# A change to a kernel

A Trainium2 kernel in raw Bass. Each change is traced through the code before it is run; then its result is given, and at the end why.

## The inputs

The reference program's inputs, by name, type and shape:

~~~text
x: float32 [8, 100, 256]
ctx_2048: float32 [8, 1444, 256]
mask_1xSxS2_ff0: float32 [1, 100, 1444]
g_xattn: float32 [2]
g_ffn: float32 [2]
L0_xattn_Wq: float32 [256, 2048]
L0_xattn_bq: float32 [2048]
L0_xattn_Wk: float32 [256, 512]
L0_xattn_bk: float32 [512]
L0_xattn_Wv: float32 [256, 512]
L0_xattn_bv: float32 [512]
L0_xattn_Wo: float32 [2048, 256]
L0_xattn_qn_w: float32 [128]
L0_xattn_kn_w: float32 [128]
L0_ffn_gate_weight: float32 [8, 256]
L0_ffn_wi: float32 [8, 256, 1024]
L0_ffn_wo: float32 [8, 1024, 256]
L1_xattn_Wq: float32 [256, 256]
L1_xattn_bq: float32 [256]
L1_xattn_Wkv: float32 [256, 512]
L1_xattn_bkv: float32 [512]
L1_xattn_Wp: float32 [256, 256]
L1_xattn_bp: float32 [256]
L1_ffn_Wr: float32 [8, 256]
L1_ffn_Wg: float32 [8, 176, 256]
L1_ffn_Wu: float32 [8, 176, 256]
L1_ffn_Wd: float32 [8, 256, 176]
L1_ffn_Wsg: float32 [352, 256]
L1_ffn_Wsu: float32 [352, 256]
L1_ffn_Wsd: float32 [256, 352]
~~~

## The kernel

This version passes the check below. Parts that the changes do not touch are left out, as marked.

~~~python
from contextlib import ExitStack
import itertools
import numpy as np
import concourse.bass as bass
from concourse import mybir
F32 = mybir.dt.float32
BF16 = mybir.dt.bfloat16
I16 = mybir.dt.int16
I32 = mybir.dt.int32
ALU = mybir.AluOpType
ACT = mybir.ActivationFunctionType
AX = mybir.AxisListType
P = 128
BANK = 512
B = 8
S = 100
T = B * S
NT = -(-T // P)
TR = T - (NT - 1) * P
SE = 1444
D = 256
DC = D // P
# ... lines 23 to 25 left out
ROUND = 12582912.0
class Space:
    def __init__(self, nc, ctx, stage):
        self.nc, self.ctx, self.stage, self.sems = nc, ctx, stage, []
        ctx.callback(self.release)
    def release(self):
        if self.sems:
            self.nc.clear_and_free_semaphores(self.sems)
            self.nc.all_engine_barrier()
    def sb(self, name, shape, dt=F32):
        return self.ctx.enter_context(self.nc.sbuf_tensor(f"{self.stage}_{name}", shape, dt))
    def ps(self, name, shape, dt=F32):
        return self.ctx.enter_context(self.nc.psum_tensor(f"{self.stage}_{name}", shape, dt))
    def sem(self, name):
        self.sems.append(self.nc.alloc_semaphore(f"{self.stage}_{name}"))
        return self.sems[-1]
class Chain:
    def __init__(self, eng, sem, base=0):
        self.eng, self.sem, self.base, self.n = eng, sem, base, 0
    def __call__(self, ins):
        self.n += 1
        ins.then_inc(self.sem, 1)
        self.eng.wait_ge(self.sem, self.base + self.n)
# ... lines 49 to 56 left out
        sp = Space(nc, ctx, "const")
        zeroed, made = sp.sem("zeroed"), sp.sem("made")
        block = ctx.enter_context(nc.Block())
        @block.gpsimd
        def _(pool):
            pool.memset(ident[:, :], 0.0).then_inc(zeroed, 1)
            pool.wait_ge(zeroed, 1)
            pool.affine_select(out=ident[:, :], in_=ident[:, :], compare_op=ALU.not_equal, fill=1.0, base=0,
                               pattern=[[-1, P]], channel_multiplier=1).then_inc(made, 1)
            pool.memset(ones[:, :], 1.0).then_inc(made, 1)
def layer_norm(nc, stage, ident, xres, xnT, xrow=None, x_src=None, g_src=None, gates=None, add_src=None, gate=None):
# ... lines 68 to 70 left out
        sp = Space(nc, ctx, stage)
        y = xrow if xrow is not None else sp.sb("y", [P, NT, D])
        junk = sp.sb("junk", [P, 2, D])
        add = sp.sb("add", [P, NT, D]) if add_src is not None else None
# ... lines 75 to 78 left out
        (g_in, cleared, summed, dve_own, mean_done, squared, var_done, sqrted, normed, turned, evac) = (sp.sem(n) for n in names)
        x_in = [sp.sem(f"x_in{i}") for i in range(3)]
        block = ctx.enter_context(nc.Block())
# ... lines 82 to 143 left out
        def _(pe):
            for j, (h, c) in enumerate(TURNS):
                for n in range(*HALVES[h]):
                    rows = P if n < NT - 1 else TR
                    at = (n - 4 * h) * P
                    if c == 0:
                        pe.wait_ge(normed, n + 1)
                    mm = pe.transpose(xt[j][:, at:at + rows], y[0:rows, n, c * P:(c + 1) * P],
                                      ident[0:rows, 0:rows])
                mm.then_inc(turned, 1)
NH, NKV, HD = 16, 4, 128
KC = -(-SE // P)
KR = SE - (KC - 1) * P
SOFT = float(HD) ** -0.5
def attention0(nc, ident, ones, xnT, ctxT, maskT, Wq, bq, Wk, bkT, Wv, bvT, Wo, qn_w, kn_w, out):
# ... lines 159 to 166 left out
    ORDER = (1, 2, 0)
    rows_of = lambda c: P if c < KC - 1 else KR
    rows_in = lambda n: P if n < NT - 1 else TR
    with ExitStack() as ctx:
        sp = Space(nc, ctx, "a0")
# ... lines 172 to 180 left out
        cx = sp.sb("cx", [P, 2, DC, SE])
# ... lines 182 to 191 left out
        wq = big[:, 0:4096].rearrange("p (c n) -> p c n", c=DC)
# ... lines 193 to 195 left out
        qst = sp.sb("qst", [P, 3, NH])
# ... lines 197 to 206 left out
        psum = sp.ps("banks", [P, 8, BANK])
        bank = [psum[:, i, :] for i in range(8)]
# ... lines 209 to 220 left out
        block = ctx.enter_context(nc.Block())
# ... lines 222 to 407 left out
        def _(dve):
# ... lines 409 to 481 left out
            def subtract(s):
# ... lines 483 to 527 left out
        def _(act):
# ... lines 529 to 570 left out
            def deviations(s):
# ... lines 572 to 575 left out
                act.activation(ksd[0:KR, KC - 1:KC], MB[0:KR, KC - 1:KC], ACT.Sqrt, bias=eps[0:KR, :],
                               scale=1.0 / HD).then_inc(k_sd, 1)
# ... lines 578 to 632 left out
def moe0(nc, ident, ones, xres, gate_col, xnT, xrow, gateT, wi, wo):
    HC = I0 // P
    W4 = 4 * CAP
    NS = 4
    with ExitStack() as ctx:
        sp = Space(nc, ctx, "m0")
        gw = sp.sb("gw", [P, DC, E0])
        before = sp.sb("before", [P, P])
# ... lines 641 to 652 left out
        psum = sp.ps("banks", [P, 8, BANK])
        bank = [psum[:, i, :] for i in range(8)]
# ... lines 655 to 660 left out
        w_in = [sp.sem(f"w_in{j}") for j in range(NS)]
        block = ctx.enter_context(nc.Block())
# ... lines 663 to 665 left out
        def _(pool):
            pool.memset(before[:, :], 1.0).then_inc(pool_own, 1)
            pool.iota(slot_no[:, :], [[1, CAP]], 0, 0, allow_small_or_imprecise_dtypes=True).then_inc(set_up, 1)
            pool.iota(index_weight[:, :, :], [[0, NT], [-1, E0]], E0, 0,
                      allow_small_or_imprecise_dtypes=True).then_inc(set_up, 1)
            pool.memset(gate[:, 0], 0.0).then_inc(set_up, 1)
            pool.wait_ge(pool_own, 1)
            pool.affine_select(out=before[:, :], in_=before[:, :], compare_op=ALU.is_gt, fill=0.0, base=0,
                               pattern=[[1, P]], channel_multiplier=-1).then_inc(set_up, 1)
        @block.sync
        def _(sync):
            sync.dma_start(gw[:, :, :], gateT.rearrange("(c p) e -> p c e", p=P)).then_inc(loaded, 16)
            for i in range(0, E0 // NS):
                for j in range(NS):
                    sync.wait_ge(e_ready, NS * i + j + 1)
                    sync.dma_start(wi_t[:, j, :, :],
                                   wi[NS * i + j].rearrange("(c p) n -> p c n", p=P)).then_inc(w_in[j], 16)
                    sync.dma_start(wo_t[:, j, :, :],
                                   wo[NS * i + j].rearrange("(c p) n -> p c n", p=P)).then_inc(w_in[j], 16)
        @block.vector
        def _(dve):
# ... lines 687 to 733 left out
        def _(act):
# ... lines 735 to 745 left out
        def _(pe):
# ... lines 747 to 813 left out
NROUT = E1 * F1 // P
NCH1 = -(-(E1 * F1 + FS1) // P)
TH = T // 2
def moe1(nc, ident, xres, gate_col, xnT, WrT, Wgu, Wd, out):
    ORDER = list(range(NROUT, NCH1)) + list(range(NROUT))
# ... lines 819 to 823 left out
    rows_of = lambda n: P if n < NT - 1 else TR
    with ExitStack() as ctx:
        sp = Space(nc, ctx, "m1")
# ... lines 827 to 841 left out
        psum = sp.ps("banks", [P, 8, BANK])
        bank = [psum[:, i, :] for i in range(8)]
# ... lines 844 to 850 left out
        block = ctx.enter_context(nc.Block())
        @block.gpsimd
        def _(pool):
# ... lines 854 to 869 left out
        def _(sync):
            sync.dma_start(gw[:, :, :], WrT.rearrange("(c p) e -> p c e", p=P)).then_inc(loaded, 16)
            for c in ORDER:
                sync.dma_start(wgu[:, c], Wgu[c]).then_inc(wgu_in[c], 16)
            sync.dma_start(wd[:, :, :], Wd.rearrange("c p d -> p c d")).then_inc(wd_in, 16)
            for n in range(NT):
                sync.wait_ge(o_done, n + 1)
                sync.dma_start(out[n * P:n * P + rows_of(n), :], res[0:rows_of(n), n, :]).then_inc(stored, 16)
            sync.wait_ge(stored, 16 * NT)
        @block.scalar
        def _(act):
# ... lines 881 to 894 left out
        def _(dve):
# ... lines 896 to 907 left out
            for i, (c, half) in enumerate(STEPS):
                to = gu[:, c, half * TH:(half + 1) * TH]
# ... lines 910 to 923 left out
        def _(pe):
# ... lines 925 to 967 left out
H1, HD1 = 16, 16
F16 = mybir.dt.float16
U8 = mybir.dt.uint8
NR = 4
RK = B * SE // NR
CH = 2 * -(-RK // (2 * P))
CR = (RK - (CH - 2) * P) // 2
# ... lines 975 to 1151 stand in the diff
            mm.then_inc(vt_ready, 1)
            pe.wait_ge(vd_done, 1)
            for k in range(DC):
                mm = pe.matmul(xps[:, 1, k * P:(k + 1) * P], ones[:, :], vdiag[:, k, :], start=True, stop=True)
# ... lines 1156 to 1187 stand in the diff
                act.copy(vint[:, j % 2].rearrange("p h c d -> p c h d"),
                         vi[:, j % 2].rearrange("p c (h d) -> p c h d", h=H1)).then_inc(v_done, 1)
        @block.vector
        def _(dve):
            own = Chain(dve, own_)
# ... lines 1193 to 1226 stand in the diff
                    dve.wait_ge(split, t - 1)
                dve.tensor_tensor(by_head(kh), by_head(kq), scale(1), ALU.mult).then_inc(khat_done, 1)
                if t and t % 3 == 0:
                    magnitudes(t - 1)
            magnitudes(NU - 1)
# ... lines 1232 to 1349 stand in the diff
    UW = (3 * BANK, RK - 3 * BANK)
    UAT = (0, 3 * BANK)
    NU = 2 * NR
    VLAG = 2 * NU + 2
# ... lines 1354 to 1368 left out
    with ExitStack() as ctx:
        sp = Space(nc, ctx, "a1")
        kb = sp.sb("kb", [P, 2, RK], F16)
        vb = sp.sb("vb", [P, 2, NR * CH, HD1], BF16)
        qb = sp.sb("qb", [P, 2, NR, T], F16)
# ... lines 1374 to 1383 stand in the diff
        pt = sp.sb("pt", [P, NR, NB, 2, P], BF16)
        mx = sp.sb("mx", [P, 2, NU])
        nb = sp.sb("nb", [P, 2])
        sums = sp.sb("sums", [P, 3, QT1, NR])
        osc = sp.sb("osc", [P, 2, QT1])
        ao = sp.sb("ao", [P, NT, C])
        wp = sp.sb("wp", [P, DC, D])
        aoT = sc[:, 0, 0:DC * T].rearrange("p (c t) -> p c t", c=DC)
# ... lines 1392 to 1403 stand in the diff
        pt_in = [sp.sem(f"pt_in{g}") for g in range(NR)]
        block = ctx.enter_context(nc.Block())
        rng = lambda g: slice(32 * g, 32 * g + 32)
        def from_one(eng, sem, value):
            if value > 0:
                eng.wait_ge(sem, value)
        @block.sync
# ... lines 1411 to 1417 stand in the diff
                    sync.dma_start(qb[rng(g), par, g, :], q_dram[h]).then_inc(kv_in[par], 16)
                sync.dma_start(vb[:, par].rearrange("p c d -> p (c d)"),
                               v_dram[h].rearrange("p c d -> p (c d)")).then_inc(kv_in[par], 16)
# ... lines 1421 to 1427 stand in the diff
                    sync.wait_ge(pv_done, NR * left_at[lt - 1] + g + 1)
                sync.dma_start(vl[:, :, g * CH:(g + 1) * CH, :].rearrange("p h c d -> p h (c d)"),
                               v_dram[4 * lt:4 * lt + 4, :, g * CH:(g + 1) * CH, :].rearrange("h p c d -> p h (c d)")
                               ).then_inc(vl_in, 16)
            def turn(t, g):
                wait_apart(sync, exp_done, NR * t + g + 1, passed)
                if t:
                    wait_apart(sync, conv_done, NR * (t - 1) + g + 1, passed)
                sync.dma_start_transpose(pp[:, g], pi[:, g, :].bitcast(I16)).then_inc(pt_in[g], 16)
            left_loads = {}
            for lt in range(NLEFT):
                begin = left_at[lt - 1] + 4 if lt else 2
# ... lines 1440 to 1452 stand in the diff
            sync.wait_ge(set_up, 1)
            for t in range(NTILE):
                for g in range(NR):
                    turn(t, g)
                kind, h, qt = order[t]
                if kind == "main" and qt == 1 and h + 1 < H1:
                    if t >= 2:
                        wait_apart(sync, pv_done, NR * (t - 1), passed)
                    head(h + 1)
                if t in left_loads:
                    load, lt, g = left_loads[t]
                    load(lt, g)
        @block.gpsimd
        def _(pool):
            pool.memset(qb[:, 1], 0.0).then_inc(q_cleared[1], 1)
            pool.memset(pi[:, :, RK:], 0).then_inc(set_up, 1)
            for t in range(NTILE):
                for g in range(NR):
                    wait_apart(pool, pt_in[g], 16 * (t + 1), passed)
                    if t:
                        wait_apart(pool, pv_done, NR * (t - 1) + g + 1, passed)
                    pool.tensor_scalar(pt[:, g], pp[:, g].bitcast(U8).rearrange("p b (q s) -> p b s q", s=2),
                                       1.0, 0.0, ALU.mult, ALU.add).then_inc(conv_done, 1)
        @block.scalar
        def _(act):
            for t in range(NTILE):
                j = group_at[t]
                act.wait_ge(bias_done, t + 1)
                if j >= 3:
                    act.wait_ge(o_own, 2 * j - 5)
                for g in range(NR):
                    if t:
                        wait_apart(act, pt_in[g], 16 * t, passed)
                    act.activation(pi[:, g, 0:RK], sc[:, (NR * t + g) % NPAIR, :], ACT.Exp,
                                   bias=nb[:, t % 2:t % 2 + 1], scale=1.0,
                                   accum_out=sums[:, j % 3, order[t][2], g:g + 1]).then_inc(exp_done, 1)
# ... lines 1489 to 1497 stand in the diff
            def bias(t):
                dve.wait_ge(max_found, t + 1)
                if t >= 2:
                    dve.wait_ge(exp_done, NR * (t - 1))
                dve.tensor_scalar(nb[:, t % 2:t % 2 + 1], top[:, t % 2:t % 2 + 1], -1.0, LN255,
                                  ALU.mult, ALU.add).then_inc(bias_done, 1)
            def sum_up(j):
                dve.tensor_reduce(osc[:, 0, 0:groups[j][3]], sums[:, j % 3, 0:groups[j][3], :], AX.X, ALU.add).then_inc(o_own, 1)
# ... lines 1506 to 1508 left out
            def outputs(j):
                kind, h, first, count = groups[j]
# ... lines 1511 to 1565 left out
        def _(pe):
# ... lines 1567 to 1596 left out
            def weigh(what, tile, u):
                values, to = what
# ... lines 1599 to 1650 left out
                                   start=(c == 0), stop=(c == DC - 1))
                mm.then_inc(res_ready, 1)
def build_program(nc, a, out):
    def dram(name, shape, dt=F32):
# ... lines 1655 to 1664 stand in the diff
        constants(nc, ident, ones)
        xres, gates = sp.sb("xres", [P, NT, D]), sp.sb("gates", [P, 4])
        g_src = [a[n][0:1, i:i + 1] for i in range(2) for n in ("g_xattn", "g_ffn")]
        layer_norm(nc, "ln0", ident, xres, xnT, x_src=a["x"], g_src=g_src, gates=gates)
        attention0(nc, ident, ones, xnT, a["ctxT"], a["maskT"], a["Wq0"], a["bq0"], a["Wk0"], a["bk0T"], a["Wv0"],
                   a["bv0T"], a["Wo0"], a["qn_w"], a["kn_w"], add0.rearrange("(b s) d -> b s d", b=B))
        with nc.sbuf_tensor("all_xrow", [P, NT, D], F32) as xrow:
# ... lines 1672 to 1680 stand in the diff
    row = lambda v: v.reshape(1, -1)
    col = lambda v: v.reshape(-1, 1)
    pad = np.zeros((NCH1 * P - E1 * F1 - FS1, D), np.float32)
    rows = lambda routed, shared: np.concatenate([routed.reshape(E1 * F1, D), shared, pad]).reshape(NCH1, P, D)
# ... lines 1685 to 1711 left out
~~~

## The check

Each version is built for the chip and then run in the instruction-level simulator with its race detector on. The run must end, and the outputs must be finite and agree with the reference within bounds. A version can fail by a data race, a semaphore race, a deadlock, NaN or inf, wrong values, a read of memory that it has not written, or a refusal by the build. The simulator fills memory that was never written with NaN and refuses most reads of bytes that still belong to an earlier tile.

## Change 1, to the kernel above

~~~diff
--- before.py
+++ after.py
@@ -975,177 +975,197 @@
 NM = -(-RK // BANK)
 LW = RK - (NM - 1) * BANK
 LN255 = float(np.log(255.0))
+QSCALE = float(HD1) ** -0.5
 QT1 = T // P
 NMAIN = H1 * QT1
 NLEFT = H1 // 4
 NTILE = NMAIN + NLEFT
-def kv1(nc, ident, ones, ctxT, Wkv, bkv, k_dram, v_dram, sv_dram):
+def kvq1(nc, ident, ones, xres, gate_col, bp, xnT, Wq, bq, ctxT, Wkv, bkv, sq, svc, q_dram, k_dram, v_dram):
     NPAIR = CH // 2
     NU = NR * NPAIR
     assert NPAIR == 2 * NM
     rows_in = lambda t: P if t % NPAIR < NPAIR - 1 else CR
-    def keys_of(u, c):
-        at = 2 * u * P
-        return slice(at + c * P, at + (c + 1) * P) if u < NPAIR - 1 else slice(at + c, RK, 2)
+    keys_in = lambda t: (2, P) if t % NPAIR < NPAIR - 1 else (1, 2 * CR)
+    def key_block(u, c):
+        at = 2 * u * P + c * P
+        return slice(at, min(at + P, RK))
+    def value_block(u, c):
+        return slice(2 * u * P + c, min(2 * (u + 1) * P, RK), 2)
     C = H1 * HD1
-    NPIECE, ON_POOL = 8, (6, 7)
+    NPIECE = 8
     PC = NR * CH // NPIECE
-    ORDER = (0, 1, 6, 2, 3, 4, 7, 5)
+    NS = 4
     with ExitStack() as ctx:
         sp = Space(nc, ctx, "kv")
         w = sp.sb("w", [P, DC, 2 * C])
         bias = sp.sb("bias", [P, 2 * C])
-        brest = sp.sb("brest", [P, 2, C])
-        bsplit = sp.sb("bsplit", [P, C], BF16)
+        brest = sp.sb("brest", [P, 2, 2 * C])
+        bsplit = sp.sb("bsplit", [P, 2 * C], BF16)
+        wq = sp.sb("wq", [P, DC, C])
+        qbias = sp.sb("qbias", [P, C])
+        bpb = sp.sb("bpb", [P, D])
         ones16 = sp.sb("ones16", [P, P], BF16)
         cx = sp.sb("ctx", [P, DC, RK])
         vrow = sp.sb("vrow", [P, NR * CH, C])
-        vraw = sp.sb("vraw", [P, 2, 2, C])
         vi = sp.sb("vi", [P, 2, PC, C], I16)
-        vint = sp.sb("vint", [P, 4, H1, PC, HD1], BF16)
+        vint = sp.sb("vint", [P, 2, H1, PC, HD1], BF16)
         ki = sp.sb("ki", [P, 2, 2 * C], I16)
         kst = sp.sb("kst", [P, 2, 3, 2 * H1])
         khat = sp.sb("khat", [P, 2, 2 * C])
-        ksplit = sp.sb("ksplit", [P, 2, 2, H1, 2, HD1], F16)
-        kT = sp.sb("kT", [P, 2, 4, BANK], F16)
+        ksplit = sp.sb("ksplit", [P, NS, 4, 2, 4, 2, HD1], F16)
+        kT = sp.sb("kT", [P, NS, 4, 2 * P], F16)
         vabs = sp.sb("vabs", [P, 2, C])
-        vcol = sp.sb("vcol", [P, DC, 3])
+        vcol = sp.sb("vcol", [P, DC, 2])
+        later = vrow[:, 3 * CH:4 * CH, :].rearrange("p c n -> p (c n)")
+        q = later[:, 0:NT * C].rearrange("p (n c) -> p n c", n=NT)
+        qst = later[:, 1792:1792 + 3 * NT * H1].rearrange("p (i n h) -> p i n h", i=3, n=NT)
+        qi = later[:, 2200:2200 + NT * C // 2].bitcast(I16).rearrange("p (n c) -> p n c", n=NT)
+        qrep = later[:, 3100:3100 + NT * C].bitcast(F16).rearrange("p (n h s d) -> p n h s d", n=NT, h=H1, s=2)
+        qT = sp.sb("qT", [P, NT, 4, P], F16)
         vdiag = sp.sb("vdiag", [P, DC, P])
         vsc = sp.sb("vsc", [P, C])
-        id16 = sp.sb("id16", [P, P], F16)
-        kps = sp.ps("kp", [P, 2, 2, C])
-        vps = sp.ps("vp", [P, 2, 2, C])
-        tps = sp.ps("tp", [P, 2, 2, 4, P], F16)
+        kps = sp.ps("kp", [P, 3, 2, C])
+        vps = sp.ps("vp", [P, 3, 2, C])
         xps = sp.ps("xp", [P, 2, BANK])
-        names = ("w_in", "cx_used", "k_ready", "v_ready", "k_read", "v_evac", "v_added", "own", "khat_done",
-                 "hi_done", "split", "turned", "t_evac", "vm_ready", "vt_ready", "vd_done", "vs_ready", "vsc_done", "stored",
-                 "id_done", "v_cleared", "b_split", "vi_done", "vp_done", "vp_round", "v_done", "sv_done", "passed")
-        (w_in, cx_used, k_ready, v_ready, k_read, v_evac, v_added, own_, khat_done,
-         hi_done, split, turned, t_evac, vm_ready, vt_ready, vd_done, vs_ready, vsc_done, stored,
-         id_done, v_cleared, b_split, vi_done, vp_done, vp_round, v_done, sv_done, passed) = (sp.sem(n) for n in names)
+        names = ("w_in", "k_ready", "v_ready", "k_read", "v_evac", "own", "khat_done",
+                 "hi_done", "split", "vm_ready", "vt_ready", "vd_done", "vs_ready", "vsc_done",
+                 "v_cleared", "b_split", "vi_done", "v_done",
+                 "wq_in", "bp_in", "bp_own", "q_cleared", "q_ready", "q_evac", "q_scaled", "q_int", "q_rep", "q_turned", "q_stored")
+        (w_in, k_ready, v_ready, k_read, v_evac, own_, khat_done,
+         hi_done, split, vm_ready, vt_ready, vd_done, vs_ready, vsc_done,
+         v_cleared, b_split, vi_done, v_done,
+         wq_in, bp_in, bp_own, q_cleared, q_ready, q_evac, q_scaled, q_int, q_rep, q_turned, q_stored) = (sp.sem(n) for n in names)
         cx_in = [sp.sem(f"cx_in{m}") for m in range(NM)]
-        stored_k = [sp.sem(f"stored_k{i}") for i in range(2)]
+        turned = [sp.sem(f"turned{i}") for i in range(NS)]
+        stored_k = [sp.sem(f"stored_k{i}") for i in range(NS)]
         stored_v = [sp.sem(f"stored_v{i}") for i in range(2)]
         block = ctx.enter_context(nc.Block())
         width = [BANK] * (NM - 1) + [LW]
+        q_rows = lambda n: P if n < NT - 1 else TR
+        q_out = [(kps, vps)[n // 3][:, n % 3, 0, :] for n in range(NT - 1)] + [xps[:, 0, 0:C]]
         @block.sync
         def _(sync):
+            sync.dma_start(wq[:, :, :], Wq.rearrange("(c p) n -> p c n", p=P)).then_inc(wq_in, 16)
+            sync.dma_start(qbias[:, :], bq.to_broadcast([P, C])).then_inc(wq_in, 16)
             sync.dma_start(bias[:, :], bkv.to_broadcast([P, 2 * C])).then_inc(w_in, 16)
             sync.dma_start(w[:, :, :], Wkv.rearrange("(c p) n -> p c n", p=P)).then_inc(w_in, 16)
             def load(r, m):
                 if r:
-                    sync.wait_ge(cx_used, NM * (r - 1) + m + 1)
+                    sync.wait_ge(v_ready, NPAIR * (r - 1) + 2 * m + 2)
                 at = m * BANK
                 sync.dma_start(cx[:, :, at:at + width[m]],
                                ctxT[:, :, r * RK + at:r * RK + at + width[m]].rearrange("c p n -> p c n")
                                ).then_inc(cx_in[m], 16)
-            def store(r, m):
-                sync.wait_ge(t_evac, NPAIR * r + 2 * (m + 1))
+            def turn(t):
+                sync.wait_ge(split, t + 1)
+                if t >= NS:
+                    sync.wait_ge(stored_k[t % NS], 16 * (t // NS))
+                sync.dma_start_transpose(kT[:, t % NS].rearrange("p q (c n) -> p (q c) n", c=2),
+                                         ksplit[:, t % NS].rearrange("p q c h s d -> p (q c h s d)")
+                                         ).then_inc(turned[t % NS], 16)
+            def store(t):
+                r, u = divmod(t, NPAIR)
+                count, n = keys_in(t)
+                sync.wait_ge(turned[t % NS], 16 * (t // NS + 1))
+                sync.dma_start(k_dram[:, r, :, 2 * u * P:2 * u * P + count * n].rearrange("q p n -> p q n"),
+                               kT[:, t % NS, :, 0:count * n]).then_inc(stored_k[t % NS], 16)
+            def queries():
+                sync.wait_ge(q_scaled, 1)
                 for i in range(4):
-                    dst = k_dram.rearrange("(q i) (g r) n -> i g r q n", i=4, g=NR)
-                    dst = dst[i, r, :, :, m * BANK:m * BANK + width[m]]
-                    sync.dma_start(dst, kT[32 * i:32 * i + 32, m % 2, :, 0:width[m]]).then_inc(stored_k[m % 2], 16)
+                    sync.dma_start(sq[32 * i:32 * i + 32, NMAIN:NTILE],
+                                   qst[0:TR, 1, NT - 1, :].rearrange("t (l i) -> t i l", i=4)[:, i],
+                                   allow_slow_non_contiguous=True).then_inc(q_stored, 16)
+                sync.wait_ge(q_rep, NT)
+                sync.dma_start_transpose(qT[:, :, :, :].rearrange("p n q t -> p (n q) t"),
+                                         qrep.rearrange("p n h s d -> p (n h s d)")).then_inc(q_turned, 16)
+                sync.wait_ge(q_turned, 16)
+                for q4 in range(4):
+                    to = q_dram[4 * q4:4 * q4 + 4].rearrange("h p t -> (h p) t")
+                    sync.dma_start(to[:, 0:(NT - 1) * P].rearrange("p (n t) -> p n t", t=P), qT[:, 0:NT - 1, q4, :]
+                                   ).then_inc(q_stored, 16)
+                    sync.dma_start(to[:, (NT - 1) * P:T], qT[:, NT - 1, q4, 0:TR]).then_inc(q_stored, 16)
             for m in range(NM):
                 load(0, m)
-            for r in range(0, NR - 1):
-                for m in range(NM):
-                    store(r, m)
-                    load(r + 1, m)
-            for m in range(NM):
-                store(NR - 1, m)
-            sync.wait_ge(sv_done, 1)
-            sync.dma_start(sv_dram.rearrange("(c p) a -> p c a", p=P), vcol[:, :, 1:2],
-                           allow_slow_non_contiguous=True).then_inc(stored, 16)
-            for j in ORDER:
-                if j in ON_POOL:
-                    slot = 2 + ON_POOL.index(j)
-                    sync.wait_ge(vp_round, slot - 1)
-                else:
-                    slot = j % 2
-                    sync.wait_ge(v_done, j + 1)
+            sync.dma_start(bpb[:, :], bp.to_broadcast([P, D])).then_inc(bp_in, 16)
+            queries()
+            for t in range(NU):
+                r, u = divmod(t, NPAIR)
+                if u % 2 == 1 and r + 1 < NR:
+                    load(r + 1, u // 2)
+                turn(t)
+                if t >= 2:
+                    store(t - 2)
+            store(NU - 2)
+            store(NU - 1)
+            for j in range(NPIECE):
+                sync.wait_ge(v_done, j + 1)
                 at = slice(j * PC, (j + 1) * PC)
                 sync.dma_start(v_dram[:, :, at, :].rearrange("h p c d -> p h (c d)"),
-                               vint[:, slot].rearrange("p h c d -> p h (c d)")
-                               ).then_inc(stored if j in ON_POOL else stored_v[slot], 16)
-            sync.wait_ge(stored, 16 * (1 + len(ON_POOL)))
+                               vint[:, j % 2].rearrange("p h c d -> p h (c d)")).then_inc(stored_v[j % 2], 16)
+            sync.wait_ge(q_stored, 16 * 12)
             for i in range(2):
-                sync.wait_ge(stored_v[i], 16 * (NPIECE - len(ON_POOL)) // 2)
-            for i in range(2):
-                sync.wait_ge(stored_k[i], 16 * 4 * NR * NM // 2)
+                sync.wait_ge(stored_v[i], 16 * NPIECE // 2)
+            for i in range(NS):
+                sync.wait_ge(stored_k[i], 16 * NU // NS)
         @block.gpsimd
         def _(pool):
-            pool.tensor_copy(id16[:, :], ident[:, :]).then_inc(id_done, 1)
-            for r in range(NR):
+            pool.memset(q[:, NT - 1, :], 0.0).then_inc(q_cleared, 1)
+            for r in range(NR - 1):
                 i = pool.memset(vrow[:, (r + 1) * CH - 2:(r + 1) * CH, :], 0.0)
             i.then_inc(v_cleared, 1)
-            pool.wait_ge(w_in, 32)
-            pool.wait_ge(v_cleared, 1)
+            pool.wait_ge(bp_in, 16)
+            pool.tensor_scalar(bpb[:, :], bpb[:, :], gate_col, None, ALU.mult).then_inc(bp_own, 1)
+            pool.wait_ge(bp_own, 1)
+            pool.tensor_tensor(xres[:, :, :], xres[:, :, :], bpb[:, :].unsqueeze(1).to_broadcast([P, NT, D]),
+                               ALU.add).then_inc(bp_own, 1)
+            pool.wait_ge(q_rep, NT)
+            pool.memset(vrow[:, NR * CH - 2:NR * CH, :], 0.0).then_inc(v_cleared, 1)
             def lower(t):
-                n = rows_in(t)
-                kh = khat[0:n, t % 2, :].rearrange("p (c h d) -> p c h d", c=2, h=H1)
+                count, n = keys_in(t)
+                kh = khat[0:n, t % 2, :].rearrange("p (c q h d) -> p c q h d", c=2, q=4, h=4)
                 pool.wait_ge(hi_done, t + 1)
-                for c in range(2):
-                    i = pool.tensor_tensor(ksplit[0:n, t % 2, c, :, 1, :], kh[:, c], ksplit[0:n, t % 2, c, :, 0, :],
+                for c in range(count):
+                    i = pool.tensor_tensor(ksplit[0:n, t % NS, :, c, :, 1, :], kh[:, c], ksplit[0:n, t % NS, :, c, :, 0, :],
                                            ALU.subtract)
                 i.then_inc(split, 1)
             for t in range(NU):
-                n, at = rows_in(t), t // NPAIR * CH + 2 * (t % NPAIR)
-                pool.wait_ge(v_evac, t + 1)
-                pool.tensor_tensor(vrow[0:n, at:at + 2, :], vraw[0:n, t % 2, :, :],
-                                   bias[0:n, C:2 * C].unsqueeze(1).to_broadcast([n, 2, C]), ALU.add).then_inc(v_added, 1)
-                if t:
-                    lower(t - 1)
-            lower(NU - 1)
-            pool.wait_ge(vsc_done, 1)
-            for n, j in enumerate(ON_POOL):
-                v = vrow[:, j * PC:(j + 1) * PC, :]
-                pool.tensor_tensor(v, v, vsc[:, :].unsqueeze(1).to_broadcast([P, PC, C]), ALU.mult).then_inc(vp_done, 1)
-                pool.wait_ge(vp_done, n + 1)
-                pool.tensor_scalar(vint[:, 2 + n].rearrange("p h c d -> p c h d"),
-                                   v.rearrange("p c (h d) -> p c h d", h=H1), ROUND, ROUND, ALU.add,
-                                   ALU.subtract).then_inc(vp_round, 1)
+                lower(t)
         @block.tensor
         def _(pe):
+            pe.wait_ge(wq_in, 32)
+            for n in range(NT):
+                for k in range(DC):
+                    mm = pe.matmul(q_out[n][0:q_rows(n), :], xnT[:, k, n * P:n * P + q_rows(n)], wq[:, k, :],
+                                   start=(k == 0), stop=(k == DC - 1))
+                mm.then_inc(q_ready, 1)
             pe.wait_ge(w_in, 32)
-            pe.wait_ge(id_done, 1)
             pe.wait_ge(b_split, 1)
-            def turn(t):
-                n = rows_in(t)
-                pe.wait_ge(split, t + 1)
-                if t >= 2:
-                    pe.wait_ge(t_evac, t - 1)
-                for c in range(2):
-                    for q in range(4):
-                        mm = pe.transpose(tps[:, t % 2, c, q, 0:n],
-                                          ksplit[0:n, t % 2, c, 4 * q:4 * q + 4].rearrange("p h s d -> p (h s d)"),
-                                          id16[0:n, 0:n])
-                mm.then_inc(turned, 1)
             for t in range(NU):
                 r, u = divmod(t, NPAIR)
                 n = rows_in(t)
+                count, nk = keys_in(t)
                 if u % 2 == 0:
                     pe.wait_ge(cx_in[u // 2], 16 * (r + 1))
-                if t >= 2:
-                    pe.wait_ge(k_read, t - 1)
-                for c in range(2):
-                    pe.matmul(kps[0:n, t % 2, c, :], ones16[:, 0:n], bsplit[:, :], start=True, stop=False)
+                if t >= 3:
+                    pe.wait_ge(k_read, t - 2)
+                else:
+                    pe.wait_ge(q_evac, t + 1)
+                for c in range(count):
+                    pe.matmul(kps[0:nk, t % 3, c, :], ones16[:, 0:nk], bsplit[:, 0:C], start=True, stop=False)
                     for k in range(DC):
-                        mm = pe.matmul(kps[0:n, t % 2, c, :], cx[:, k, keys_of(u, c)], w[:, k, 0:C],
+                        mm = pe.matmul(kps[0:nk, t % 3, c, :], cx[:, k, key_block(u, c)], w[:, k, 0:C],
                                        start=False, stop=(k == DC - 1))
                 mm.then_inc(k_ready, 1)
-                if t >= 2:
-                    pe.wait_ge(v_evac, t - 1)
+                if t >= 3:
+                    pe.wait_ge(v_evac, t - 2)
+                else:
+                    pe.wait_ge(q_evac, t + 4)
                 for c in range(2):
+                    pe.matmul(vps[0:n, t % 3, c, :], ones16[:, 0:n], bsplit[:, C:2 * C], start=True, stop=False)
                     for k in range(DC):
-                        mm = pe.matmul(vps[0:n, t % 2, c, :], cx[:, k, keys_of(u, c)], w[:, k, C:2 * C],
-                                       start=(k == 0), stop=(k == DC - 1))
+                        mm = pe.matmul(vps[0:n, t % 3, c, :], cx[:, k, value_block(u, c)], w[:, k, C:2 * C],
+                                       start=False, stop=(k == DC - 1))
                 mm.then_inc(v_ready, 1)
-                if u % 2 == 1:
-                    pe.nop().then_inc(cx_used, 1)
-                if t >= 2:
-                    turn(t - 2)
-            turn(NU - 2)
-            turn(NU - 1)
             pe.wait_ge(vm_ready, 1)
             for k in range(DC):
                 mm = pe.transpose(xps[:, 0, k * P:(k + 1) * P], vabs[:, 0, k * P:(k + 1) * P], ident[:, :])
@@ -1156,32 +1176,28 @@
             mm.then_inc(vs_ready, 1)
         @block.scalar
         def _(act):
-            def out_of_psum(t):
-                n, u = rows_in(t), t % NPAIR
-                m = u // 2
-                used = NM // 2 * (t // NPAIR) + m // 2
-                if u % 2 == 0 and used:
-                    act.wait_ge(stored_k[m % 2], 16 * 4 * used)
-                act.wait_ge(turned, t + 1)
-                at = (u % 2) * 2 * P
-                act.copy(kT[:, m % 2, :, at:at + 2 * n].rearrange("p q (n c) -> p c q n", c=2),
-                         tps[:, t % 2, :, :, 0:n]).then_inc(t_evac, 1)
+            act.wait_ge(q_int, 1)
+            for n in range(NT):
+                act.copy(qrep[:, n], qi[:, n, :].rearrange("p (h d) -> p h d", h=H1).unsqueeze(2).to_broadcast([P, H1, 2, HD1])
+                         ).then_inc(q_rep, 1)
             for t in range(NU):
-                n = rows_in(t)
+                n, at = rows_in(t), t // NPAIR * CH + 2 * (t % NPAIR)
+                count, nk = keys_in(t)
                 act.wait_ge(v_ready, t + 1)
-                if t >= 2:
-                    act.wait_ge(v_added, t - 1)
-                act.copy(vraw[0:n, t % 2, :, :], vps[0:n, t % 2, :, :]).then_inc(v_evac, 1)
+                if t % NPAIR == NPAIR - 1:
+                    act.wait_ge(v_cleared, 1 if t < NU - 1 else 2)
+                if t == 3 * NPAIR:
+                    act.wait_ge(q_turned, 16)
+                    act.wait_ge(q_stored, 16 * 12)
+                act.copy(vrow[0:n, at:at + 2, :], vps[0:n, t % 3, :, :]).then_inc(v_evac, 1)
                 act.wait_ge(khat_done, t + 1)
-                if t >= 2:
-                    act.wait_ge(turned, t - 1)
-                act.copy(ksplit[0:n, t % 2, :, :, 0, :].rearrange("p c h d -> p (c h) d"),
-                         khat[0:n, t % 2, :].rearrange("p (g d) -> p g d", d=HD1)).then_inc(hi_done, 1)
-                if t >= 2:
-                    out_of_psum(t - 2)
-            out_of_psum(NU - 2)
-            out_of_psum(NU - 1)
-            for j in range(NPIECE - len(ON_POOL)):
+                if t >= NS:
+                    act.wait_ge(turned[t % NS], 16 * (t // NS))
+                for c in range(count):
+                    i = act.copy(ksplit[0:nk, t % NS, :, c, :, 0, :],
+                                 khat[0:nk, t % 2, c * C:(c + 1) * C].rearrange("p (q h d) -> p q h d", q=4, h=4))
+                i.then_inc(hi_done, 1)
+            for j in range(NPIECE):
                 act.wait_ge(vi_done, j + 1)
                 if j >= 2:
                     act.wait_ge(stored_v[j % 2], 16 * (j // 2))
@@ -1193,34 +1209,52 @@
             own(dve.memset(ones16[:, :], 1.0))
             own(dve.memset(bsplit[:, :], 0.0))
             own(dve.memset(vabs[:, 0, :], 0.0))
+            dve.wait_ge(q_cleared, 1)
+            dve.wait_ge(wq_in, 32)
+            for n in range(NT):
+                dve.wait_ge(q_ready, n + 1)
+                dve.tensor_tensor(q[0:q_rows(n), n, :], q_out[n][0:q_rows(n), :], qbias[0:q_rows(n), :],
+                                  ALU.add).then_inc(q_evac, 1)
             dve.wait_ge(w_in, 32)
-            own(dve.tensor_copy(bsplit[0:1, :], bias[0:1, 0:C]))
+            own(dve.tensor_copy(bsplit[0:1, :], bias[0:1, :]))
             for i, p in ((1, 32), (2, 64)):
-                own(dve.tensor_copy(bsplit[p:p + 1, :], bias[p:p + 1, 0:C]))
-                own(dve.tensor_tensor(brest[p:p + 1, 0, :], bias[p:p + 1, 0:C], bsplit[p:p + 1, :], ALU.subtract))
+                own(dve.tensor_copy(bsplit[p:p + 1, :], bias[p:p + 1, :]))
+                own(dve.tensor_tensor(brest[p:p + 1, 0, :], bias[p:p + 1, :], bsplit[p:p + 1, :], ALU.subtract))
                 own(dve.tensor_copy(bsplit[p:p + 1, :], brest[p:p + 1, 0, :]))
                 if i == 2:
                     own(dve.tensor_tensor(brest[p:p + 1, 1, :], brest[p:p + 1, 0, :], bsplit[p:p + 1, :], ALU.subtract))
                     own(dve.tensor_copy(bsplit[p:p + 1, :], brest[p:p + 1, 1, :]))
             dve.nop().then_inc(b_split, 1)
+            qh = q.rearrange("p n (h d) -> p n h d", h=H1)
+            dve.wait_ge(q_evac, NT)
+            own(dve.tensor_reduce(qst[:, 0], qh, AX.X, ALU.max, apply_absolute_value=True))
+            own(dve.tensor_scalar(qst[:, 1], qst[:, 0], QSCALE / 127.0, 1e-8, ALU.mult, ALU.max))
+            dve.nop().then_inc(q_scaled, 1)
+            own(dve.reciprocal(qst[:, 2], qst[:, 1]))
+            own(dve.tensor_scalar(qst[:, 2], qst[:, 2], QSCALE, None, ALU.mult))
+            dve.tensor_copy(sq[:, 0:NMAIN].rearrange("p (h n) -> p n h", h=H1), qst[:, 1, 0:QT1])
+            dve.tensor_tensor(qi.rearrange("p n (h d) -> p n h d", h=H1), qh,
+                              qst[:, 2].unsqueeze(3).to_broadcast([P, NT, H1, HD1]), ALU.mult).then_inc(q_int, 1)
             by_head = lambda ap: ap.rearrange("p (h d) -> p h d", d=HD1)
             def magnitudes(t):
                 j = t // 3
                 at = t // NPAIR * CH + 2 * (t % NPAIR)
-                dve.wait_ge(v_added, t + 1)
-                dve.wait_ge(v_cleared, 1)
+                dve.wait_ge(v_evac, t + 1)
+                if t % NPAIR == NPAIR - 1:
+                    dve.wait_ge(v_cleared, 1 if t < NU - 1 else 2)
                 own(dve.tensor_reduce(vabs[:, 1, :], vrow[:, at - 4:at + 2, :].rearrange("p c d -> p d c"), AX.X,
                                       ALU.max, apply_absolute_value=True))
                 own(dve.tensor_tensor(vabs[:, 0, :], vabs[:, 0, :], vabs[:, 1, :], ALU.max))
             for t in range(NU):
-                n, b = rows_in(t), t % 2
-                st, kh, kq = kst[0:n, b], khat[0:n, b, :], ki[0:n, b, :]
-                kp = kps[0:n, b].rearrange("p c n -> p (c n)")
-                scale = lambda i: st[:, i, :].unsqueeze(2).to_broadcast([n, 2 * H1, HD1])
+                (count, n), b = keys_in(t), t % 2
+                H = count * H1
+                st, kh, kq = kst[0:n, b], khat[0:n, b, 0:count * C], ki[0:n, b, 0:count * C]
+                kp = kps[0:n, t % 3, 0:count, :].rearrange("p c n -> p (c n)")
+                scale = lambda i: st[:, i, 0:H].unsqueeze(2).to_broadcast([n, H, HD1])
                 dve.wait_ge(k_ready, t + 1)
-                own(dve.tensor_reduce(st[:, 0, :], by_head(kp), AX.X, ALU.max, apply_absolute_value=True))
-                own(dve.tensor_scalar(st[:, 1, :], st[:, 0, :], 1.0 / 127.0, 1e-8, ALU.mult, ALU.max))
-                own(dve.reciprocal(st[:, 2, :], st[:, 1, :]))
+                own(dve.tensor_reduce(st[:, 0, 0:H], by_head(kp), AX.X, ALU.max, apply_absolute_value=True))
+                own(dve.tensor_scalar(st[:, 1, 0:H], st[:, 0, 0:H], 1.0 / 127.0, 1e-8, ALU.mult, ALU.max))
+                own(dve.reciprocal(st[:, 2, 0:H], st[:, 1, 0:H]))
                 dve.tensor_tensor(by_head(kq), by_head(kp), scale(2), ALU.mult).then_inc(k_read, 1)
                 dve.wait_ge(k_read, t + 1)
                 if t >= 2:
@@ -1232,118 +1266,20 @@
             dve.nop().then_inc(vm_ready, 1)
             dve.wait_ge(vt_ready, 1)
             own(dve.tensor_reduce(vcol[:, :, 0], xps[:, 0, 0:C].rearrange("p (k n) -> p k n", k=DC), AX.X, ALU.max))
-            own(dve.tensor_scalar(vcol[:, :, 1], vcol[:, :, 0], 1.0 / 127.0, 1e-8, ALU.mult, ALU.max))
-            dve.nop().then_inc(sv_done, 1)
-            own(dve.reciprocal(vcol[:, :, 2], vcol[:, :, 1]))
+            own(dve.tensor_scalar(svc[:, :], vcol[:, :, 0], 1.0 / 127.0, 1e-8, ALU.mult, ALU.max))
+            own(dve.reciprocal(vcol[:, :, 1], svc[:, :]))
             for k in range(DC):
-                own(dve.tensor_scalar(vdiag[:, k, :], ident[:, :], vcol[:, k, 2:3], None, ALU.mult))
+                own(dve.tensor_scalar(vdiag[:, k, :], ident[:, :], vcol[:, k, 1:2], None, ALU.mult))
             dve.nop().then_inc(vd_done, 1)
             dve.wait_ge(vs_ready, 1)
             dve.tensor_copy(vsc[:, :], xps[:, 1, 0:C]).then_inc(vsc_done, 1)
             dve.wait_ge(vsc_done, 1)
-            for j in range(NPIECE - len(ON_POOL)):
+            for j in range(NPIECE):
                 if j >= 2:
                     dve.wait_ge(v_done, j - 1)
                 dve.tensor_tensor(vi[:, j % 2], vrow[:, j * PC:(j + 1) * PC, :],
                                   vsc[:, :].unsqueeze(1).to_broadcast([P, PC, C]), ALU.mult).then_inc(vi_done, 1)
-def q1(nc, ident, xres, gate_col, bp, xnT, Wq, bq, q_dram, nsq_dram, nsql_dram):
-    C = H1 * HD1
-    scale = float(HD1) ** -0.5
-    with ExitStack() as ctx:
-        sp = Space(nc, ctx, "q1")
-        w = sp.sb("w", [P, DC, C])
-        bias = sp.sb("bias", [P, C])
-        q = sp.sb("q", [P, NT, C])
-        st = sp.sb("st", [P, 4, NT, H1])
-        nsq_t = sp.sb("nsq_t", [P, H1, QT1])
-        qrep = sp.sb("qrep", [P, NT, H1, 2, HD1], F16)
-        qT = sp.sb("qT", [P, 2, T], F16)
-        id16 = sp.sb("id16", [P, P], F16)
-        bpb = sp.sb("bpb", [P, D])
-        psum = sp.ps("qp", [P, 4, BANK])
-        tps = [sp.ps(f"tp{i}", [P, T], F16) for i in range(2)]
-        names = ("w_in", "q_ready", "own", "rep", "turned", "t_evac", "stored", "id_done", "nsq", "bp_in", "bp_own")
-        (w_in, q_ready, own_, rep, turned, t_evac, stored, id_done, nsq, bp_in, bp_own) = (
-            sp.sem(n) for n in names)
-        stored_q = [sp.sem(f"stored_q{i}") for i in range(2)]
-        block = ctx.enter_context(nc.Block())
-        rows_of = lambda n: P if n < NT - 1 else TR
-        @block.sync
-        def _(sync):
-            sync.dma_start(w[:, :, :], Wq.rearrange("(c p) n -> p c n", p=P)).then_inc(w_in, 16)
-            sync.dma_start(bias[:, :], bq.to_broadcast([P, C])).then_inc(w_in, 16)
-            sync.dma_start(bpb[:, :], bp.to_broadcast([P, D])).then_inc(bp_in, 16)
-            sync.wait_ge(nsq, 1)
-            sync.dma_start(nsq_dram, nsq_t[:, :, :].rearrange("p h n -> p (h n)")).then_inc(stored, 16)
-            sync.dma_start(nsql_dram, st[0:TR, 3, NT - 1, :]).then_inc(stored, 16)
-            for q4 in range(H1 // 4):
-                sync.wait_ge(t_evac, q4 + 1)
-                sync.dma_start(q_dram[4 * q4:4 * q4 + 4].rearrange("h p t -> (h p) t"),
-                               qT[:, q4 % 2, :]).then_inc(stored_q[q4 % 2], 16)
-            sync.wait_ge(stored, 32)
-            for i in range(2):
-                sync.wait_ge(stored_q[i], 16 * H1 // 8)
-        @block.gpsimd
-        def _(pool):
-            pool.tensor_copy(id16[:, :], ident[:, :]).then_inc(id_done, 1)
-            pool.memset(q[:, NT - 1, :], 0.0).then_inc(id_done, 1)
-            pool.wait_ge(bp_in, 16)
-            pool.tensor_scalar(bpb[:, :], bpb[:, :], gate_col, None, ALU.mult).then_inc(bp_own, 1)
-            pool.wait_ge(bp_own, 1)
-            pool.tensor_tensor(xres[:, :, :], xres[:, :, :], bpb[:, :].unsqueeze(1).to_broadcast([P, NT, D]), ALU.add)
-        @block.tensor
-        def _(pe):
-            pe.wait_ge(w_in, 32)
-            for n in range(NT):
-                rows = rows_of(n)
-                for k in range(DC):
-                    mm = pe.matmul(psum[0:rows, n // 2, (n % 2) * C:(n % 2 + 1) * C], xnT[:, k, n * P:n * P + rows],
-                                   w[:, k, :], start=(k == 0), stop=(k == DC - 1))
-                mm.then_inc(q_ready, 1)
-            pe.wait_ge(rep, 1)
-            pe.wait_ge(id_done, 2)
-            for q4 in range(H1 // 4):
-                if q4 >= 2:
-                    pe.wait_ge(t_evac, q4 - 1)
-                for n in range(NT):
-                    rows = rows_of(n)
-                    mm = pe.transpose(tps[q4 % 2][:, n * P:n * P + rows],
-                                      qrep[0:rows, n, 4 * q4:4 * q4 + 4].rearrange("p h s d -> p (h s d)"),
-                                      id16[0:rows, 0:rows])
-                mm.then_inc(turned, 1)
-        @block.scalar
-        def _(act):
-            for q4 in range(H1 // 4):
-                act.wait_ge(turned, q4 + 1)
-                if q4 >= 2:
-                    act.wait_ge(stored_q[q4 % 2], 16 * (q4 // 2))
-                act.copy(qT[:, q4 % 2, :], tps[q4 % 2][:, :]).then_inc(t_evac, 1)
-        @block.vector
-        def _(dve):
-            own = Chain(dve, own_)
-            dve.wait_ge(w_in, 32)
-            dve.wait_ge(id_done, 2)
-            for n in range(NT):
-                rows = rows_of(n)
-                if n % 2 == 0:
-                    dve.wait_ge(q_ready, min(n + 2, NT))
-                own(dve.tensor_tensor(q[0:rows, n, :], psum[0:rows, n // 2, (n % 2) * C:(n % 2 + 1) * C],
-                                      bias[0:rows, :], ALU.add))
-            qh = q[:, :, :].rearrange("p n (h d) -> p n h d", h=H1)
-            own(dve.tensor_scalar(q[:, :, :], q[:, :, :], scale, None, ALU.mult))
-            own(dve.tensor_reduce(st[:, 0], qh, AX.X, ALU.max, apply_absolute_value=True))
-            own(dve.tensor_scalar(st[:, 1], st[:, 0], 1.0 / 127.0, 1e-8, ALU.mult, ALU.max))
-            own(dve.reciprocal(st[:, 2], st[:, 1]))
-            own(dve.tensor_scalar(st[:, 3], st[:, 1], -1.0, None, ALU.mult))
-            dve.tensor_copy(nsq_t[:, :, :].rearrange("p h n -> p n h"), st[:, 3, 0:QT1]).then_inc(nsq, 1)
-            own(dve.tensor_tensor(qh, qh, st[:, 2].unsqueeze(3).to_broadcast([P, NT, H1, HD1]), ALU.mult))
-            own(dve.tensor_scalar(q[:, :, :], q[:, :, :], ROUND, ROUND, ALU.add, ALU.subtract))
-            for n in range(NT):
-                i = dve.tensor_copy(qrep[:, n], qh[:, n].unsqueeze(2).to_broadcast([P, H1, 2, HD1]))
-                own(i)
-            dve.nop().then_inc(rep, 1)
-            dve.nop().then_inc(own_, 1)
-def attention1(nc, ident, q_dram, nsq_dram, nsql_dram, k_dram, v_dram, sv_dram, Wp, xres, gate_col):
+def attention1(nc, ident, q_dram, k_dram, v_dram, sq, svc, Wp, xres, gate_col):
     C = H1 * HD1
     NPAIR = 6
     NB = CH // 2
@@ -1374,10 +1310,7 @@
         kl = sp.sb("kl", [P, 4, RK], F16)
         vl = sp.sb("vl", [P, 4, NR * CH, HD1], BF16)
         ql = sp.sb("ql", [P, H1, TR], F16)
-        nsq = sp.sb("nsq", [P, NTILE])
-        sq = sp.sb("sq", [P, NTILE])
         top = sp.sb("top", [P, 2])
-        svc = sp.sb("svc", [P, DC])
         sc = sp.sb("sc", [P, NPAIR, RK])
         pi = sp.sb("pi", [P, NR, NB * 2 * P], U8)
         pp = sp.sb("pp", [P, NR, NB, P], I16)
@@ -1392,12 +1325,12 @@
         psum = sp.ps("banks", [P, 8, BANK])
         flat = psum[:, :, :].rearrange("p b n -> p (b n)")
         OB = (6, 7)
-        names = ("nsq_in", "w_in", "kv_in0", "kv_in1", "vl_in", "a_ready", "a_done", "dve_ready", "bias_done", "exp_done",
+        names = ("w_in", "kv_in0", "kv_in1", "vl_in", "a_ready", "a_done", "bias_done", "exp_done",
                  "conv_done", "pv_done", "o_own", "o_evac", "set_up", "aot_ready", "aot_evac",
                  "res_ready", "res_done", "passed", "q_cleared0", "q_cleared1", "max_found")
-        (nsq_in, w_in, kv_in0, kv_in1, vl_in, a_ready, a_done, dve_ready, bias_done, exp_done, conv_done, pv_done, o_own, o_evac,
+        (w_in, kv_in0, kv_in1, vl_in, a_ready, a_done, bias_done, exp_done, conv_done, pv_done, o_own, o_evac,
          set_up, aot_ready, aot_evac, res_ready, res_done, passed, q_cleared0, q_cleared1, max_found) = (sp.sem(n) for n in names)
-        N_WEIGHTS, N_HEAD = 2 + NR, 16 * (2 + NR)
+        N_WEIGHTS, N_HEAD = 1 + NR, 16 * (1 + 2 * NR)
         kv_in = (kv_in0, kv_in1)
         q_cleared = (q_cleared0, q_cleared1)
         kl_in = [sp.sem(f"kl_in{g}") for g in range(NR)]
@@ -1411,7 +1344,8 @@
         def _(sync):
             def head(h):
                 par = h % 2
-                sync.dma_start(kb[:, par, :], k_dram[h]).then_inc(kv_in[par], 16)
+                for g in range(NR):
+                    sync.dma_start(kb[rng(g), par, :], k_dram[h // 4, g, rng(h % 4), :]).then_inc(kv_in[par], 16)
                 if h < 2:
                     sync.wait_ge(q_cleared[par], 1)
                 for g in range(NR):
@@ -1421,7 +1355,7 @@
             def left_keys(lt, g):
                 if lt:
                     sync.wait_ge(a_done, NU * left_at[lt - 1] + 2 * g + 2)
-                sync.dma_start(kl[rng(g), :, :], k_dram[4 * lt:4 * lt + 4, rng(g), :].rearrange("h p n -> p h n")
+                sync.dma_start(kl[rng(g), :, :], k_dram[lt, g].rearrange("(i r) n -> r i n", i=4)
                                ).then_inc(kl_in[g], 16)
             def left_values(lt, g):
                 if lt:
@@ -1440,13 +1374,6 @@
                 for n in range(2 * NR):
                     left_loads[begin + 2 * n] = (left_keys if n % 2 == 0 else left_values, lt, n // 2)
             head(0)
-            sync.dma_start(nsq[:, 0:NMAIN], nsq_dram).then_inc(nsq_in, 16)
-            for i in range(4):
-                sync.dma_start(nsq[32 * i:32 * i + 32, NMAIN:NTILE],
-                               nsql_dram.rearrange("t (l i) -> i t l", i=4)[i],
-                               allow_slow_non_contiguous=True).then_inc(nsq_in, 16)
-            sync.dma_start(svc[:, :], sv_dram.rearrange("(c p) a -> p (c a)", p=P),
-                           allow_slow_non_contiguous=True).then_inc(w_in, 16)
             for g in range(NR):
                 sync.dma_start(ql[rng(g)], q_dram[:, :, QT1 * P:T].rearrange("h p t -> p h t")).then_inc(w_in, 16)
             sync.dma_start(wp[:, :, :], Wp.rearrange("(c p) n -> p c n", p=P)).then_inc(w_in, 16)
@@ -1489,9 +1416,6 @@
         @block.vector
         def _(dve):
             dve.memset(qb[:, 0], 0.0).then_inc(q_cleared[0], 1)
-            dve.wait_ge(nsq_in, 16 * 5)
-            dve.tensor_scalar(sq[:, :], nsq[:, :], -1.0, None, ALU.mult).then_inc(dve_ready, 1)
-            dve.wait_ge(dve_ready, 1)
             def largest(t):
                 dve.wait_ge(a_done, NU * (t + 1))
                 dve.tensor_reduce(top[:, t % 2:t % 2 + 1], mx[:, t % 2, :], AX.X, ALU.max).then_inc(max_found, 1)
@@ -1655,10 +1579,8 @@
         return nc.dram_tensor(name, shape, dt, kind="Internal").ap()
     add0 = dram("add_0", (T, D))
     q_dram = dram("q_int", (H1, 2 * HD1, T), F16)
-    nsq_dram, nsql_dram = dram("q_scale", (P, NMAIN)), dram("q_scale_last", (TR, H1))
-    k_dram = dram("k_split", (H1, P, RK), F16)
+    k_dram = dram("k_split", (H1 // 4, NR, P, RK), F16)
     v_dram = dram("v_int", (H1, P, NR * CH, HD1), BF16)
-    sv_dram = dram("v_scale", (H1 * HD1, 1))
     with ExitStack() as ctx:
         sp = Space(nc, ctx, "all")
         ident, ones, xnT = sp.sb("ident", [P, P]), sp.sb("ones", [P, P]), sp.sb("xnT", [P, DC, T])
@@ -1672,9 +1594,10 @@
             layer_norm(nc, "ln1", ident, xres, xnT, xrow, add_src=add0, gate=gates[:, 0:1])
             moe0(nc, ident, ones, xres, gates[:, 1:2], xnT, xrow, a["gateT0"], a["wi0"], a["wo0"])
         layer_norm(nc, "ln2", ident, xres, xnT)
-        kv1(nc, ident, ones, a["ctxT"], a["Wkv1"], a["bkv1"], k_dram, v_dram, sv_dram)
-        q1(nc, ident, xres, gates[:, 2:3], a["bp1"], xnT, a["Wq1"], a["bq1"], q_dram, nsq_dram, nsql_dram)
-        attention1(nc, ident, q_dram, nsq_dram, nsql_dram, k_dram, v_dram, sv_dram, a["Wp1"], xres, gates[:, 2:3])
+        with nc.sbuf_tensor("all_sq", [P, NTILE], F32) as sq, nc.sbuf_tensor("all_svc", [P, DC], F32) as svc:
+            kvq1(nc, ident, ones, xres, gates[:, 2:3], a["bp1"], xnT, a["Wq1"], a["bq1"], a["ctxT"], a["Wkv1"], a["bkv1"],
+                 sq, svc, q_dram, k_dram, v_dram)
+            attention1(nc, ident, q_dram, k_dram, v_dram, sq, svc, a["Wp1"], xres, gates[:, 2:3])
         layer_norm(nc, "ln3", ident, xres, xnT)
         moe1(nc, ident, xres, gates[:, 3:4], xnT, a["gateT1"], a["Wgu1"], a["Wd1"], out)
 def lay_out(i):
~~~

### Trace

1. Inventory, in diff order.
- Header and buffers: `kvq1` replaces `kv1` and `q1`. Keys and values get separate slices. `ksplit` and `kT` get four slots, and `vraw`, `id16` and `tps` go. `q`, `qst`, `qi`, `qrep` become views of `vrow`. PSUM `kps`, `vps`, `xps` and the semaphore list change.
- Sync: query loads, DMA transposes `turn`, `store`, `queries`.
- Pool: clears, the `xres` update, `lower`.
- PE: query matmuls, and the V bias through PSUM.
- Scalar: `qrep`, direct `vrow` evacuation, the high half of `ksplit`.
- Vector: query quantisation, `svc`, all eight value pieces.
- `attention1`: `kb`/`kl` loads, `N_WEIGHTS`, `N_HEAD`, `nsq` removed. Build: `k_dram` shape, `sq` and `svc` allocated outside.

2. Constants: RK = 11552/4 = 2888, CH = 24, NPAIR = 12, NU = 48, CR = 36, NM = 6, LW = 328, NT = 7, TR = 32, QT1 = 6, NMAIN = 96, NTILE = 100.

3. Space. Stage bytes per partition: w 4096, bias 2048, brest 4096, bsplit 1024, wq 2048, qbias 1024, bpb 1024, ones16 256, ctx 23104, vrow 98304, vi 12288, vint 12288, ki 2048, kst 768, khat 4096, ksplit 8192, kT 8192, vabs 2048, vcol 16, qT 7168, vdiag 1024, vsc 1024. That is 196176. Outside: ident 512, ones 512, xnT 6400, xres 7168, gates 16, sq 400, svc 8 = 15016. The total is 211192, against the about 208 KiB that the Trainium skill's SBUF page leaves after the descriptor scratch. It fits by about 1,600 bytes, enough for rounding a few small tensors. PSUM is 3 + 3 + 2 = 8 banks, exactly full.

4. Do the aliased views overlap? `later` covers chunks 72 to 95, 6144 floats: `q` 0–1792, `qst` 1792–2128, `qi` 2200–3096, `qrep` 3100–4892. They are disjoint. The early clears touch chunks 22–23, 46–47 and 70–71. Chunks 94–95 lie at 5632–6144, beyond `qrep`.

5. When does V overwrite the views? First at t = 36 (at = 72), where scalar waits `q_turned` 16 and `q_stored` 192. `queries` increments 4 + 8 = 12 times 16 = 192, so a full count means every DMA landed. DVE's reads of `q` and `qst` precede `q_int` on its FIFO, and scalar waited for `q_int`. Closed.

6. Query PSUM. Outputs n = 0–2 use the `kps` banks, 3–5 the `vps` banks, 6 `xps` bank 0. KV trip t = 0 waits `q_evac` 1 for kps 0 and 4 for vps 0; t = 2 waits 3 and 6. Bank `xps` 0 is rewritten only after `vm_ready`, far behind DVE's seventh evacuation. From t = 3, `k_read` and `v_evac` ≥ t − 2 mean unit t − 3 is out of bank t % 3. Right.

7. Accumulation bits. Blocks c = 0 and c = 1 share a bank, each opening with `start=True` on the bias matmul. Opening c = 1 clears the bank's bits, but group c = 0 has already ended and its data stays. Nothing accumulates there again.

8. Do keys and values pair up? `key_block(0,1)` is keys 128–255; `key_block(11,0)` is 2816–2887, 72 keys with count 1. `value_block(u,c)` gives partition p the key 256u + 2p + c. In `attention1` the 16-bit transpose of byte weights gives partition p the keys 256b + 2p + s, so natural key order with strided values agrees; u = 11 has 36 rows on each side.

9. Transpose layout. `ksplit` free order is q, c, (h s d), so 8 blocks of 128 columns land at `kT[:, q, c*128 + key]` with row 32i + 16s + d. `store` puts rows into `k_dram[q, r, p, n]`. At t = 11 block c = 1 and rows 72–127 are stale, yet slot 3 was fully written at t = 3 and 7, and only `count * n` = 72 columns are stored. No unwritten byte is read.

10. Slot recycling. At t = 4 scalar waits `turned[0]` ≥ 16 before rewriting `ksplit` slot 0, and Pool follows via `hi_done`. `turn(4)` waits `stored_k[0]` ≥ 16, whose store was issued in trip 2. At t = 47: `turned[3]` ≥ 176 and `stored_k[3]` ≥ 176, the eleven earlier rounds. The final wait is 16·48/4 = 192. One DMA per slot semaphore is in flight. All transposes issue from SP, one stream.

11. Can sync block itself? At t = 1 it waits `v_ready` 2 for `load(1, 0)`; PE reaches that from row 0 loads and `q_evac`. Mid trip t = 13 waits `v_ready` 14: PE needs `v_evac` 11, scalar's trip 10, which needs `turned` of unit 5 and older, issued long before. `queries` depends on DVE and scalar, which need only `wq_in`, `w_in`, `q_cleared` and query matmuls. No cycle. `load(r+1, m)` after `v_ready` 12r + 2m + 2 follows the last matmul on that block, PE completing in order.

12. Values. `magnitudes` runs at units 2, 5, …, 47 and waits `v_evac`; units 11, 23, 35 need `v_cleared` 1, and 47 needs 2, which matches the two increments. Pieces 6 and 7 read `vrow` after unit 47. `vi` slots wait `v_done` j − 1; `vint` slots wait `stored_v`, ending at 64.

13. Query values. `qst[:,1]` = max(|q|·QSCALE/127, 1e-8), and `qi` multiplies by QSCALE over it: algebraically the old scaling, with the int16 write doing the rounding as `ki` does. Rows 32–127 of n = 6 come from Pool's memset, ordered by `q_cleared`. `qrep` blocks (n, q) match the `q_dram` rows.

14. Alignment of the `qrep` transpose source: 3100·4 = 12400 bytes, 16 modulo 32 past the start of chunk 72. The DMA page lists "32-byte aligned" SBUF for the transpose. Whether the builder tests the source, and what base `vrow` gets, no printed line says. This remains a residual doubt, not a finding.

15. `attention1`. A head now issues 4 `kb`, 4 `qb` and 1 `vb` transfers: 9·16 = `N_HEAD` 144. Weights are 4 `ql` plus `wp` = 5. `kl` reads `k_dram[lt, g]` as (i r), matching step 9. `sq` columns 0–95 come from DVE and 96–99 from DMAs awaited at 192; `svc[p, c]` equals the old `sv_dram` reading. Consumers in left-out lines cannot be checked.

16. Forecast: no race, cycle or unwritten read follows from the printed lines. The riskiest new access is V evacuation over the query scratch at t = 36, closed by `act.wait_ge(q_stored, 16 * 12)`. The leading doubts are the 16-byte transpose offset and the margin of about 1,600 bytes, both build matters. A pass is expected.

Verdict before the run: it passes the check (chance of passing: 80 in 100).

### Result

The version passed the check. It also gave the right result on a Trainium2 chip.

## Why change 1 passed

A near version failed with a data race:

~~~text
PsumBankConflict: PSUM bank conflict (core 0): DVE READ(kv_kp) and the earlier PE WRITE(kv_kp) both use PSUM bank 0, partitions 0-31, and nothing orders them: the earlier instruction is PE instruction #3036 and engine DVE is only synchronized with PE instructions through #3034.
Prior Instruction I-9138 :  PE Matmult out=[dt.float32@kv_kp_set+256:[[1536, 128], [1, 256]]] in=[dt.float32@kv_wq_set+256:[[512, 128], [1, 256]], dt.float32@all_xnT_set+928:[[1600, 128], [1, 128]]] start_tensor_calc=False stop_tensor_calc=True tile_size=(128, 128) tile_position=(0, 0)  update:S[kv_q_ready]++1
[cut]
~~~

From that version to this one (the hunks that bear on the fault; 3 others are left out):

~~~diff
--- before.py
+++ after.py
@@ -1043,5 +1043,5 @@
         width = [BANK] * (NM - 1) + [LW]
         q_rows = lambda n: P if n < NT - 1 else TR
-        q_out = [kps[:, n // 2, n % 2, :] for n in range(NT - 1)] + [vps[:, 0, 0, :]]
+        q_out = [(kps, vps)[n // 3][:, n % 3, 0, :] for n in range(NT - 1)] + [xps[:, 0, 0:C]]
         @block.sync
         def _(sync):
@@ -1150,5 +1150,5 @@
                     pe.wait_ge(k_read, t - 2)
                 else:
-                    pe.wait_ge(q_evac, 2 * t + 2)
+                    pe.wait_ge(q_evac, t + 1)
                 for c in range(count):
                     pe.matmul(kps[0:nk, t % 3, c, :], ones16[:, 0:nk], bsplit[:, 0:C], start=True, stop=False)
@@ -1159,6 +1159,6 @@
                 if t >= 3:
                     pe.wait_ge(v_evac, t - 2)
-                elif t == 0:
-                    pe.wait_ge(q_evac, NT)
+                else:
+                    pe.wait_ge(q_evac, t + 4)
                 for c in range(2):
                     pe.matmul(vps[0:n, t % 3, c, :], ones16[:, 0:n], bsplit[:, C:2 * C], start=True, stop=False)
~~~

The near version broke in the query projection: seven tiles leave PSUM through Vector while PE is already writing the next one. Each `kps` or `vps` slot is one 2 KiB bank, 2 × 256 fp32. The near version's `q_out = [kps[:, n // 2, n % 2, :] ...` put tiles 0 and 1 in bank 0.

Its message shows this. The PE write at `kv_kp_set+256` takes `all_xnT_set+928`, that is 800 + 128: tile 1, `k` = 1. Vector is ordered only through #3034, two matmuls before #3036. The reader is therefore likely tile 0's evacuation after `q_ready` 1. The columns are disjoint, yet the PSUM page says that two engines must be kept apart by bank × quadrant, not by address; the message reports the same.

Here `(kps, vps)[n // 3][:, n % 3, 0, :]` plus `xps[:, 0, 0:C]` gives seven tiles seven banks, so PE's next tile never lands in the bank being read. Reuse follows the new layout: unit t rewrites `kps` bank t after `pe.wait_ge(q_evac, t + 1)` and `vps` bank t after `pe.wait_ge(q_evac, t + 4)`. For t = 0 to 2 these are tiles t and t + 3.

The trace in hindsight. The forecast was right. Step 6 decided it: it gives each query tile its own bank and recounts the waits correctly (1 and 4, then 3 and 6). It tested only later reuse, though, not Vector reading one tile while PE writes the next; step 16 named the `vrow` scratch as the riskiest access instead.

Step 7's "Nothing accumulates there again" is too broad, for it holds only within the unit: unit t + 3 opens the same columns with `start=True` and accumulates with `start=False`. Its conclusion stands, since `k_read` and `v_evac` come first.

Step 1 lists `xps` among the PSUM buffers that change, but its declaration is the same in both versions; only its use changes, since it now also takes query tile 6. The other counts hold, the 211192 bytes and the spare of about 1,600 included. The build and chip run settle the space doubt, and show that this version's transpose source was accepted and gave the right result. Steps 14 and 15 left points open on unseen lines.

To carry over. When matmul outputs are moved into shared PSUM, check that no tile being read by Vector shares a bank and quadrant with the tile PE writes next, even at disjoint columns, and re-derive the reuse waits from the new layout.
